# A change to a kernel

A Trainium2 kernel in Tile for eight cores. Each change is traced through the code before it is run; then its result is given, and at the end why.

## The reference

~~~python
import numpy as np
import jax
import jax.numpy as jnp
def _softmax(x, axis=-1):
    return jax.nn.softmax(x, axis=axis)
def _gelu(x):
    return jax.nn.gelu(x, approximate=True)
def _silu(x):
    return jax.nn.silu(x)
def _sigmoid(x):
    return jax.nn.sigmoid(x)
def _layernorm(x, axis=-1, eps=1e-05):
    m = jnp.mean(x, axis=axis, keepdims=True)
    v = jnp.var(x, axis=axis, keepdims=True)
    return (x - m) / jnp.sqrt(v + eps)
def _scatter_add(tgt, idx, src, axis=0):
    return tgt.at[idx].add(src)
def _segment_sum(src, seg, n):
    return jax.ops.segment_sum(src, seg, n)
kernel_name = 'mk_macaron_d1_jaxref_r8_598669'
def setup_float32(seed: int=0):
    np.random.seed(seed)
    _w = jnp.asarray
    def _L0_attn_setup():
        import jax, jax.numpy as jnp
        import numpy as np
        B_SZ, L, H, P = (4, 512, 128, 128)
        R_MIN, R_MAX, MAX_PHASE = (0.0, 1.0, 6.28)
        key = jax.random.key(0)
        ks = jax.random.split(key, 8)
        inputs = jax.random.normal(ks[0], (B_SZ, L, H), dtype=jnp.float32)
        u1 = jax.random.uniform(ks[1], (P,))
        nu = -0.5 * jnp.log(u1 * (R_MAX ** 2 - R_MIN ** 2) + R_MIN ** 2)
        nu_log = jnp.log(nu)
        u2 = jax.random.uniform(ks[2], (P,))
        theta_log = jnp.log(MAX_PHASE * u2)
        B_re = jax.random.normal(ks[3], (P, H)) * jnp.sqrt(0.5 / P)
        B_im = jax.random.normal(ks[4], (P, H)) * jnp.sqrt(0.5 / P)
        C_re = jax.random.normal(ks[5], (H, P)) * jnp.sqrt(1.0 / H)
        C_im = jax.random.normal(ks[6], (H, P)) * jnp.sqrt(1.0 / H)
        D = jax.random.normal(ks[7], (H,))
        diag_lambda = jnp.exp(-jnp.exp(nu_log) + 1j * jnp.exp(theta_log))
        gamma_log = jnp.log(jnp.sqrt(1.0 - jnp.abs(diag_lambda) ** 2))
        return {'inputs': inputs, 'nu_log': nu_log.astype(jnp.float32), 'theta_log': theta_log.astype(jnp.float32), 'B_re': B_re.astype(jnp.float32), 'B_im': B_im.astype(jnp.float32), 'C_re': C_re.astype(jnp.float32), 'C_im': C_im.astype(jnp.float32), 'D': D.astype(jnp.float32), 'gamma_log': gamma_log.astype(jnp.float32)}
    _L0_attn_in = _L0_attn_setup()
    def _L0_ffn_setup():
        import jax, jax.numpy as jnp
        import numpy as np
        DIM = 128
        HIDDEN = 512
        N_EXPERTS = 8
        K = 2
        TEMP = 1.0
        def _expert_ffn(xf, wa, ba, wb, bb):
            h = xf @ wa.T + ba
            h1, h2 = jnp.split(h, 2, axis=-1)
            h = jax.nn.silu(h1) * h2
            return h @ wb.T + bb
        key = jax.random.key(0)
        ks = jax.random.split(key, 7)
        s = 0.02
        x = jax.random.normal(ks[0], (4, 256, DIM), dtype=jnp.float32)
        router_w = jax.random.normal(ks[1], (N_EXPERTS, DIM), dtype=jnp.float32) * s
        router_b = jnp.zeros((N_EXPERTS,), dtype=jnp.float32)
        w1 = jax.random.normal(ks[2], (N_EXPERTS, 2 * HIDDEN, DIM), dtype=jnp.float32) * s
        b1 = jnp.zeros((N_EXPERTS, 2 * HIDDEN), dtype=jnp.float32)
        w2 = jax.random.normal(ks[3], (N_EXPERTS, DIM, HIDDEN), dtype=jnp.float32) * s
        b2 = jnp.zeros((N_EXPERTS, DIM), dtype=jnp.float32)
        return {'x': x, 'router_w': router_w, 'router_b': router_b, 'w1': w1, 'b1': b1, 'w2': w2, 'b2': b2}
    _L0_ffn_in = _L0_ffn_setup()
    _d = {'L0_attn_inputs': _L0_attn_in['inputs'], 'L0_attn_nu_log': _L0_attn_in['nu_log'], 'L0_attn_theta_log': _L0_attn_in['theta_log'], 'L0_attn_B_re': _L0_attn_in['B_re'], 'L0_attn_B_im': _L0_attn_in['B_im'], 'L0_attn_C_re': _L0_attn_in['C_re'], 'L0_attn_C_im': _L0_attn_in['C_im'], 'L0_attn_D': _L0_attn_in['D'], 'L0_attn_gamma_log': _L0_attn_in['gamma_log'], 'L0_ffn_router_w': _L0_ffn_in['router_w'], 'L0_ffn_router_b': _L0_ffn_in['router_b'], 'L0_ffn_w1': _L0_ffn_in['w1'], 'L0_ffn_b1': _L0_ffn_in['b1'], 'L0_ffn_w2': _L0_ffn_in['w2'], 'L0_ffn_b2': _L0_ffn_in['b2']}
    _x0 = _d['L0_attn_inputs']
    _d['L0_attn_inputs'] = jax.random.normal(jax.random.fold_in(jax.random.key(0), 1), (4, 1024, 128), dtype=_x0.dtype)
    del _x0
    return _d
def reference_float32(L0_attn_inputs, L0_attn_nu_log, L0_attn_theta_log, L0_attn_B_re, L0_attn_B_im, L0_attn_C_re, L0_attn_C_im, L0_attn_D, L0_attn_gamma_log, L0_ffn_router_w, L0_ffn_router_b, L0_ffn_w1, L0_ffn_b1, L0_ffn_w2, L0_ffn_b2):
    def _L0_attn_ref(inputs, nu_log, theta_log, B_re, B_im, C_re, C_im, D, gamma_log):
        import jax, jax.numpy as jnp
        import numpy as np
        B_SZ, L, H, P = (4, 512, 128, 128)
        R_MIN, R_MAX, MAX_PHASE = (0.0, 1.0, 6.28)
        batch_size, input_length, _ = inputs.shape
        Lambda = jnp.exp(-jnp.exp(nu_log) + 1j * jnp.exp(theta_log))
        Bmat = B_re + 1j * B_im
        Cmat = C_re + 1j * C_im
        gamma = jnp.exp(gamma_log)
        B_norm = Bmat * gamma[:, None]
        def apply_step(elem_i, elem_j):
            a_i, bu_i = elem_i
            a_j, bu_j = elem_j
            return (a_j * a_i, a_j * bu_i + bu_j)
        Ls = jnp.broadcast_to(Lambda, (batch_size, input_length, Lambda.shape[0]))
        Bu = jnp.einsum('ph,blh->blp', B_norm, inputs.astype(B_norm.dtype))
        _, xs = jax.lax.associative_scan(apply_step, (Ls, Bu), axis=1)
        Cx = jnp.einsum('hp,blp->blh', Cmat, xs).real
        Du = D * inputs
        return Cx + Du
    def _L0_ffn_ref(x, router_w, router_b, w1, b1, w2, b2):
        import jax, jax.numpy as jnp
        import numpy as np
        DIM = 128
        HIDDEN = 512
        N_EXPERTS = 8
        K = 2
        TEMP = 1.0
        def _expert_ffn(xf, wa, ba, wb, bb):
            h = xf @ wa.T + ba
            h1, h2 = jnp.split(h, 2, axis=-1)
            h = jax.nn.silu(h1) * h2
            return h @ wb.T + bb
        b, t, d = x.shape
        logits = (x @ router_w.T + router_b) / TEMP
        topk_val, topk_idx = jax.lax.top_k(logits, K)
        weights = jax.nn.softmax(topk_val, axis=-1)
        xf = x.reshape(-1, d)
        outs = jax.vmap(_expert_ffn, in_axes=(None, 0, 0, 0, 0))(xf, w1, b1, w2, b2)
        outs = jnp.transpose(outs, (1, 0, 2))
        idx = topk_idx.reshape(-1, K)
        gathered = jnp.take_along_axis(outs, idx[:, :, None], axis=1)
        combined = (gathered * weights.reshape(-1, K, 1)).sum(axis=1)
        return combined.reshape(b, t, d)
    x = L0_attn_inputs
    x = x + 0.5 * _L0_ffn_ref(_layernorm(x, axis=-1), L0_ffn_router_w, L0_ffn_router_b, L0_ffn_w1, L0_ffn_b1, L0_ffn_w2, L0_ffn_b2)
    x = x + _L0_attn_ref(_layernorm(x, axis=-1), L0_attn_nu_log, L0_attn_theta_log, L0_attn_B_re, L0_attn_B_im, L0_attn_C_re, L0_attn_C_im, L0_attn_D, L0_attn_gamma_log)
    x = x + 0.5 * _L0_ffn_ref(_layernorm(x, axis=-1), L0_ffn_router_w, L0_ffn_router_b, L0_ffn_w1, L0_ffn_b1, L0_ffn_w2, L0_ffn_b2)
    return x
_drawn_inputs = setup_float32
def setup_float32(seed=0):
    import zlib
    import numpy as np
    out = dict(_drawn_inputs(seed))
    spreads = {'L0_ffn_router_b': (0.0, 0.355), 'L0_ffn_b1': (0.0, 0.8), 'L0_ffn_b2': (0.0, 0.1)}
    factors = {'L0_ffn_w1': 8.0, 'L0_ffn_w2': 8.0}
    for name, (base, spread) in spreads.items():
        noise = np.random.default_rng([zlib.crc32(name.encode()), seed]).standard_normal(out[name].shape)
        drawn = base * np.exp(spread * noise) if base else spread * noise
        out[name] = jnp.asarray(drawn.astype(out[name].dtype))
    for name, factor in factors.items():
        out[name] = (out[name] * factor).astype(out[name].dtype)
    return out
def setup_inputs():
    return {k: jnp.asarray(v).astype(jnp.bfloat16) for k, v in setup_float32(0).items()}
def reference(**inputs):
    out = reference_float32(**{k: v.astype(jnp.float32) for k, v in inputs.items()})
    return jax.tree.map(lambda v: v.astype(jnp.bfloat16), out)
~~~

## The kernel

This version passes the check below. Parts that the changes do not touch are left out, as marked.

~~~python
import contextlib
import math
import concourse.bass as bass
from concourse import mybir
F32 = mybir.dt.float32
F16 = mybir.dt.float16
BF16 = mybir.dt.bfloat16
ACT = mybir.ActivationFunctionType
OP = mybir.AluOpType
AX = mybir.AxisListType
ET = mybir.EngineType
P = 128
Q = P - 1
E = 8
NB = 4
GROUPS = [list(range(8))]
MAGIC = 12582912.0
TRANSPOSES = ((1, (0,)), (1, (1, 2)), (2, (0, 1, 2, 3)), (1, (3, 4)), (1, (5, 6)), (1, (7,)), (2, (4, 5, 6, 7)))
POOL_TINY = 142
WARM = 10
URGENT = {-40: 0.75, -39: 0.5, -38: 1, -37: 0.5, -80: 1}
BOUNCE = ("r3",)
AHEAD = {"DVE": 100, "ACT": 300, "POOL": 200, "PE": 0}
XD = ("r0", "R1", "R3")
NORM_V = ("r0", "r1", "l0", "l2", "R0", "R1")
OFF1, OFF2 = (0, 2, 4, 6), (1, 3, 5)
FINE = {"PRM0": -4, "PRM3": 4, "P2OFFm0": 2.1, "PRm3": 4}
YLEAD, P2OFF, RPR, STEP1, STEP2 = 0.6, 1.1, -3, 8, 7
SLOTS = {"p1": 2, "p2": 2, "y": 1, "m": 3, "sl": 5, "hh": 5, "p2s": 3}
def bc(ap, d, n):
    ap = ap.unsqueeze(d)
    shape = list(ap.shape)
    shape[d] = n
    return ap.broadcast_to(shape)
def input_shard_spec():
    return {"L0_attn_inputs": (None, ("core_a", "core_b", "hbm"), None)}
class Plan:
    CROSS = 200
    LAT = {
        ("ACT", "DVE"): 152, ("ACT", "POOL"): 180, ("ACT", "PE"): 200, ("ACT", "ACT"): 135,
        ("DVE", "ACT"): 200, ("DVE", "POOL"): 155, ("DVE", "PE"): 195, ("DVE", "DVE"): 127,
        ("POOL", "ACT"): 110, ("POOL", "DVE"): 110, ("POOL", "PE"): 110, ("POOL", "POOL"): 106,
        ("PE", "PE"): 0,
    }
    FILL = 105
    def __init__(self):
        self.tasks, self.writers, self.at = [], {}, {}
        self.alloc, self.users, self.free = {}, {}, {}
    def add(self, opts, r=(), w=(), pr=0, ps=None):
        k = len(self.tasks)
        self.tasks.append((opts, tuple(r), tuple(w), pr, ps))
        for key in w:
            self.writers.setdefault(key, []).append(k)
        for key in set(r) | set(w):
            self.users.setdefault(key, []).append(k)
    def place(self):
        n = len(self.tasks)
        deps = []
        for k, (opts, r, w, pr, ps) in enumerate(self.tasks):
# ... lines 60 to 73 left out
        def slot_time(tag):
            best = None
            for h in holders[tag]:
                if h is None:
                    return 0
                us = self.users[h]
                if all(u in done for u in us):
                    t = max(done[u] for u in us) + self.CROSS
                    best = t if best is None else min(best, t)
            return best
# ... lines 84 to 126 left out
        self.order = sorted(order)
        return max(done.values())
def kernel(tc, ins, outs):
    nc = tc.nc
    out = outs[0]
    x_in = ins["L0_attn_inputs"]
    v, s, g, pe, sp = nc.vector, nc.scalar, nc.gpsimd, nc.tensor, nc.sync
    with contextlib.ExitStack() as st_:
        en = st_.enter_context
        const = en(tc.sbuf_pool(name="const", bufs=1))
        pools = {
            "sl": en(tc.sbuf_pool(name="psl", bufs=SLOTS["sl"])),
            "p2s": en(tc.sbuf_pool(name="pp2s", bufs=SLOTS["p2s"])),
            "hh": en(tc.sbuf_pool(name="phh", bufs=SLOTS["hh"])),
        }
        for tag in ("p1", "p2", "y", "m"):
            pools[tag] = en(tc.psum_pool(name="ps_" + tag, bufs=SLOTS[tag]))
        en(tc.manual_schedule(engines={ET.Pool, ET.SP, ET.PE, ET.Activation, ET.DVE}))
        pl_ = Plan()
        tl = {}
        def sb(key, shape, dt):
            tl[key] = const.tile(shape, dt, name=key.replace(".", "_"))
            return tl[key]
        def pe_cost(cols, n=1):
            return lambda t: cols / (1.2 if t < 7000 else 1.95) + n
        def act_cost(n, ptr=False, sbuf=False):
            return (93 if sbuf else 50) + n / 1.2 + (94 if ptr else 0)
        def dve(n, rate=0.96, extra=0):
            return 65 + n / rate + extra
        def add(eng, cost, fn, r=(), w=(), pr=0, ps=None):
            pl_.add([(eng, cost, fn)], r, w, pr, ps)
        s.preload_act_table(ACT.Exp)
        xb = sb("xb", [P, NB, P], BF16)
        xs = x_in[:, :, :].rearrange("b p d -> p b d")
        sp.dma_start(out=xb[:, 0:1], in_=xs[:, 0:1])
        rwn = sb("rwn", [E, P], BF16)
        vec = sb("vec", [P, 4], BF16)
        for i, k in enumerate(("nu_log", "theta_log", "gamma_log")):
            s.dma_start(out=vec[:, i : i + 1], in_=ins["L0_attn_" + k][:].unsqueeze(1))
        s.dma_start(out=rwn[:], in_=ins["L0_ffn_router_w"][:, :])
        rb = sb("rb", [E, 1], BF16)
        b2n = sb("b2n", [E, P], BF16)
        lrn = sb("lrn", [P, 4, P], BF16)
        pl_.at["x0"], pl_.at["rwn"], pl_.at["vec"] = 2200, 3800, 3400
        for i in range(1, NB):
            pl_.at[f"x{i}"] = 4500
        w1T, w2T = {}, {}
# ... lines 174 to 196 left out
        ident = sb("ident", [P, P], F32)
        cmat = sb("cmat", [P, P], BF16)
        x1t = sb("x1t", [P, 2, NB, P], F16)
        NI = P + 8
# ... lines 201 to 203 left out
        ident16 = sb("ident16", [P, P], F16)
# ... lines 205 to 207 left out
        def pool_dma(key, fn, pr):
            add("POOL", 531, fn, w=[key + "'"], pr=pr)
            add("DMA" + key, 2000, lambda: None, r=[key + "'"], w=[key], pr=pr)
# ... lines 211 to 215 left out
        def iotas():
            g.iota(io[:, :P], pattern=[[1, P]], base=0, channel_multiplier=0, allow_small_or_imprecise_dtypes=True)
            g.iota(io[:, P:], pattern=[[-128, 8]], base=128 * 7, channel_multiplier=0, allow_small_or_imprecise_dtypes=True)
        add("POOL", 260, iotas, w=["io"], pr=-94)
        pool_dma("b2n", lambda: g.dma_start(out=b2n[:], in_=ins["L0_ffn_b2"][:, :]), -93)
        add("POOL", 455, lambda: g.memset(x1t[:, 1], 1.0), w=["x1s1"], pr=-70)
        pool_dma("D", lambda: g.dma_start(out=vec[:, 3:4], in_=ins["L0_attn_D"][:].unsqueeze(1)), -72)
        for i, k in enumerate(("B_re", "B_im", "C_re", "C_im")):
            pool_dma("lrn" + str(i), lambda i=i, k=k: g.dma_start(out=lrn[:, i], in_=ins["L0_attn_" + k][:, :]), -71)
        add("DVE", 70, lambda: v.memset(nhalf[:], -0.5), w=["nhalf"], pr=-100)
# ... lines 226 to 229 left out
        add("DVE", 541, lambda: v.memset(x1t[:, 0], 1.0), w=["x1s0"], pr=-99)
        add("DVE", 135, lambda: v.tensor_copy(out=identb[:], in_=ident[:]), r=["ident"], w=["identb"], pr=-60)
        add("DVE", 135, lambda: v.tensor_copy(out=ident16[:], in_=ident[:]), r=["ident"], w=["ident16"], pr=-85)
        add("ACT", 947, lambda: s.activation(out=sel[:], in_=ident[:E, :E].unsqueeze(2).broadcast_to([E, E, P]), func=ACT.Copy), r=["ident"], w=["sel"], pr=-99)
        add("DVE", 135, lambda: v.tensor_scalar(out=rwf[:], in0=rwn[:], scalar1=0.5, scalar2=None, op0=OP.mult), r=["rwn"], w=["rwf0"], pr=-90)
        add("DVE", 135, lambda: v.tensor_scalar(out=rwf[:, :Q], in0=rwf[:, :Q], scalar1=rwf[:, Q:], scalar2=None, op0=OP.subtract), r=["rwf0"], w=["rwf1"], pr=-90)
        add("DVE", 70, lambda: v.tensor_scalar(out=rwf[:, Q:], in0=rb[:], scalar1=0.5, scalar2=None, op0=OP.mult), r=["rb", "rwf1"], w=["rwf"], pr=-90)
        def new(key, tag, shape, dt):
            tl[key] = pools[tag].tile(shape, dt, name=tag, tag=tag)
            return tl[key]
        def prw():
            pe.transpose(new("prw", "m", [P, E], F32)[:], rwf[:], ident[:E, :E])
        add("PE", 60, prw, r=["rwf", "ident"], w=["prw"], pr=-90, ps=("prw", "m"))
        add("DVE", 73, lambda: v.tensor_copy(out=rwT[:], in_=tl["prw"][:]), r=["prw"], w=["rwT"], pr=-90)
        warm = sb("warm", [P, 512], BF16)
        add("DVE", 141, lambda: v.memset(warm[:], 0.0), w=["warm"], pr=-101)
        def warm_up():
            t = new("wps", "m", [P, 512], F32)
            for _ in range(9):
                pe.matmul(t[:], lhsT=warm[:, :P], rhs=warm[:], start=True, stop=True)
        add("PE", 9 * 428, warm_up, r=["warm"], w=["wps"], pr=-200, ps=("wps", "m"))
        for i in range(WARM):
            key = f"wps{i}"
            add("PE", pe_cost(512), lambda key=key: pe.matmul(new(key, "m", [P, 512], F32)[:], lhsT=warm[:, :P], rhs=warm[:], start=True, stop=True), r=["warm", "wps"], w=[key], pr=900 + i, ps=(key, "m"))
        ex = sb("ex", [P, 3], F32)
        nnu = sb("nnu", [P, 2], F32)
        th = sb("th", [P, 1], F32)
        r0 = sb("r0", [P, 2, P], F32)
        r1 = sb("r1", [P, P], F32)
        wm = sb("wm", [P, 7], F32)
        ang = sb("ang", [P, 2, NI], F32)
        rnd = sb("rnd", [P, 2, NI], F32)
        trig = sb("trig", [P, 2, NI], F32)
        trg = sb("trg", [P, 2, P], F16)
        tr16 = sb("tr16", [P, 2, P], F16)
        wtab = sb("wtab", [P, 2, 16], F32)
        wc = sb("wc", [P, 2, E], F32)
        lrT = sb("lrT", [P, 6, P], BF16)
        dD = sb("dD", [P, P], F16)
        df = sb("df", [P, 1], F32)
        TP = -92
        add("ACT", 96, lambda: s.activation(out=ex[:], in_=vec[:, 0:3], func=ACT.Exp), r=["vec"], w=["ex"], pr=TP)
        def nnus():
            v.tensor_scalar(out=nnu[:, 0:1], in0=ex[:, 0:1], scalar1=-1.0, scalar2=None, op0=OP.mult)
            v.tensor_scalar(out=nnu[:, 1:2], in0=ex[:, 0:1], scalar1=128.0, scalar2=None, op0=OP.mult)
            v.tensor_scalar(out=th[:], in0=ex[:, 1:2], scalar1=1.0 / (2 * math.pi), scalar2=None, op0=OP.mult)
        add("DVE", 210, nnus, r=["ex"], w=["nnu"], pr=TP)
        def exps():
            s.activation(out=r1[:], in_=io[:, :P], func=ACT.Exp, bias=nnu[:, 0:1], scale=nnu[:, 0:1])
            s.activation(out=wm[:], in_=io[:, P : P + 7], func=ACT.Exp, bias=nnu[:, 1:2], scale=nnu[:, 0:1])
            s.preload_act_table_set("silu_and_others")
        add("ACT", 387 + 286 + 1283, exps, r=["nnu", "io"], w=["exps"], pr=TP)
        LP = -50
        add("POOL", 594, lambda: g.tensor_scalar(out=ang[:, 0], in0=io[:], scalar1=th[:], scalar2=None, op0=OP.mult), r=["nnu", "io"], w=["ang0"], pr=LP)
        add("POOL", 512, lambda: g.tensor_scalar(out=ang[:, 1], in0=ang[:, 0], scalar1=0.25, scalar2=None, op0=OP.add), r=["ang0"], w=["ang1"], pr=LP)
        add("POOL", 1079, lambda: g.tensor_scalar(out=rnd[:], in0=ang[:], scalar1=MAGIC, scalar2=MAGIC, op0=OP.add, op1=OP.subtract), r=["ang1"], w=["rnd"], pr=LP)
        add("POOL", 712, lambda: g.tensor_tensor(out=ang[:], in0=ang[:], in1=rnd[:], op=OP.subtract), r=["rnd"], w=["ang2"], pr=LP)
        add("ACT", 320, lambda: s.activation(out=trig[:], in_=ang[:], func=ACT.Sin, scale=6.283184), r=["ang2", "exps"], w=["trig"], pr=LP)
        add("POOL", 241, lambda: g.memset(r0[:], 0.0), w=["r0z"], pr=LP)
        add("POOL", 335, lambda: g.tensor_copy(out=r0[:, :, 1:], in_=r1[:, 0:1].unsqueeze(1).broadcast_to([P, 2, P - 1])), r=["r0z", "exps"], w=["r0"], pr=LP)
        add("POOL", 894, lambda: g.tensor_scalar(out=trg[:], in0=trig[:, :, :P], scalar1=ex[:, 2:3], scalar2=None, op0=OP.mult), r=["trig"], w=["trg"], pr=LP)
        add("POOL", 336, lambda: g.tensor_copy(out=tr16[:], in_=trig[:, :, :P]), r=["trig"], w=["tr16"], pr=LP)
        add("POOL", 55, lambda: g.memset(wtab[:], 0.0), w=["wtz"], pr=LP)
        add("POOL", 171, lambda: g.tensor_tensor(out=wtab[:, :, :7], in0=trig[:, :, P : P + 7], in1=bc(wm[:], 1, 2), op=OP.mult), r=["trig", "wtz"], w=["wtab"], pr=LP)
        add("POOL", 124, lambda: g.tensor_copy(out=df[:], in_=vec[:, 3:4]), r=["D"], w=["df"], pr=LP)
        add("POOL", 574, lambda: g.tensor_scalar(out=dD[:], in0=ident[:], scalar1=df[:], scalar2=None, op0=OP.mult), r=["df", "ident"], w=["dD"], pr=LP)
        pid = v.partition_id()
        add("DVE", 77, lambda: v.tensor_copy(out=wc[:], in_=wtab[:, :, bass.ds(7 - pid, E)]), r=["wtab"], w=["wc"], pr=LP)
        def plr():
            t = new("plr", "m", [P, 4, P], BF16)
            for i in range(4):
                pe.transpose(t[:, i], lrn[:, i], identb[:])
        add("PE", pe_cost(512, 4), plr, r=["lrn0", "lrn1", "lrn2", "lrn3", "identb"], w=["plr"], pr=LP, ps=("plr", "m"))
        add("ACT", 478, lambda: s.activation(out=lrT[:, 0:4], in_=tl["plr"][:], func=ACT.Copy), r=["plr"], w=["lrT"], pr=LP)
        add("POOL", 812, lambda: g.tensor_scalar(out=lrT[:, 4:6], in0=lrT[:, 2:4], scalar1=-1.0, scalar2=None, op0=OP.mult), r=["lrT"], w=["lrN"], pr=LP)
        def prep(e):
            for h in range(2):
                hs = slice(h * 512, h * 512 + 512)
                key, tag = f"pf{e}.{h}", f"p{h + 1}"
                def mm(key=key, tag=tag, hs=hs):
                    pe.matmul(new(key, tag, [P, 512], F32)[:], lhsT=cmat[:], rhs=w1T[e][:, hs], start=True, stop=True)
                add("PE", pe_cost(512), mm, r=[f"w1T{e}", "cmat"], w=[key], pr=e - 1.5, ps=(key, tag))
                pl_.add(
                    [
                        ("ACT", 478, lambda key=key, hs=hs: s.activation(out=w1f[:Q, e, hs], in_=tl[key][:Q], func=ACT.Copy)),
                        ("DVE", 598, lambda key=key, hs=hs: v.tensor_copy(out=w1f[:Q, e, hs], in_=tl[key][:Q])),
# ... lines 316 to 319 left out
                )
        def layernorm(n, src, skey, pr, dt=F32):
            st, mv = sb(n + ".st", [P, 6], F32), sb(n + ".mv", [P, 2], F32)
            ve, rs, nm, xn = sb(n + ".ve", [P, 1], F32), sb(n + ".rs", [P, 1], F32), sb(n + ".nm", [P, 1], F32), sb(n + ".xn", [P, P], dt)
            add("DVE", 202, lambda: v.bn_stats(out=st[:], in_=src()), r=[skey], w=[n + ".st"], pr=pr)
            add("DVE", 75, lambda: v.bn_aggr(out=mv[:], in_=st[:]), r=[n + ".st"], w=[n + ".mv"], pr=pr)
            add("POOL", POOL_TINY, lambda: g.tensor_tensor(out=ve[:], in0=mv[:, 1:2], in1=epst[:], op=OP.add), r=[n + ".mv", "epst"], w=[n + ".ve"], pr=pr)
            add("POOL", 505, lambda: g.tensor_tensor(out=rs[:], in0=ve[:], in1=nhalf[:, 0:1], op=OP.pow), r=[n + ".ve", "nhalf"], w=[n + ".rs"], pr=pr)
            if n not in NORM_V:
                add("POOL", 233, lambda: g.tensor_scalar(out=nm[:], in0=mv[:, 0:1], scalar1=rs[:], scalar2=-1.0, op0=OP.mult, op1=OP.mult), r=[n + ".rs"], w=[n + ".nm"], pr=pr)
                add("ACT", 387, lambda: s.activation(out=xn[:], in_=src(), func=ACT.Identity, scale=rs[:], bias=nm[:]), r=[n + ".nm", skey, "exps"], w=[n + ".xn"], pr=pr)
            else:
                add("DVE", 256, lambda: v.tensor_scalar(out=xn[:], in0=src(), scalar1=mv[:, 0:1], scalar2=rs[:], op0=OP.subtract, op1=OP.mult), r=[n + ".rs", skey], w=[n + ".xn"], pr=pr)
            idt, ikey = (ident, "ident") if dt == F32 else (ident16, "ident16")
            add("PE", pe_cost(256 if dt == F32 else 128), lambda: pe.transpose(new(n + ".pt", "m", [P, P], dt)[:], xn[:], idt[:]), r=[n + ".xn", ikey], w=[n + ".pt"], pr=pr, ps=(n + ".pt", "m"))
        def route(n, src, skey, x1_, x1key, pr):
# ... lines 336 to 343 left out
            def ml():
                pe.matmul(new(n + ".pl", "m", [P, E], F32)[:], lhsT=x32, rhs=rwT[:], start=True, stop=True)
            add("PE", 60, ml, r=[n + ".x32", "rwT"], w=[n + ".pl"], pr=pr, ps=(n + ".pl", "m"))
            add("DVE", 77, lambda: v.max(out=mx[:], in_=tl[n + ".pl"][:]), r=[n + ".pl"], w=[n + ".mx"], pr=pr)
            add("DVE", 130, lambda: v.tensor_scalar(out=sm[:], in0=mx[:, 0:1], scalar1=mx[:, 1:2], scalar2=-1.0, op0=OP.add, op1=OP.mult), r=[n + ".mx"], w=[n + ".sm"], pr=pr)
            add("ACT", 160, lambda: s.activation(out=tn[:], in_=tl[n + ".pl"][:], func=ACT.Tanh, scale=2.0, bias=sm[:]), r=[n + ".sm", n + ".pl", "exps"], w=[n + ".t0"], pr=pr)
            add("DVE", 138, lambda: v.tensor_scalar(out=mk[:], in0=tl[n + ".pl"][:], scalar1=mx[:, 1:2], scalar2=None, op0=OP.is_ge), r=[n + ".mx", n + ".pl"], w=[n + ".mk"], pr=pr + 0.01)
            add("DVE", 77, lambda: v.scalar_tensor_tensor(out=gt[:], in0=tn[:], scalar=1.0, in1=mk[:], op0=OP.add, op1=OP.mult), r=[n + ".t0", n + ".mk"], w=[n + ".gt"], pr=pr)
            add("PE", pe_cost(128), lambda: pe.transpose(new(n + ".pg", "m", [E, P], F16)[:], gt[:], ident16[:]), r=[n + ".gt", "ident16"], w=[n + ".pg"], pr=pr, ps=(n + ".pg", "m"))
            add("ACT", 158, lambda: s.activation(out=g16[:], in_=tl[n + ".pg"][:], func=ACT.Copy, scale=0.5), r=[n + ".pg"], w=[n + ".g16"], pr=pr)
            if n in BOUNCE:
                gd, gb = nc.dram_tensor(n + "gd", (E, P), F16, kind="Internal"), sb(n + ".gb", [P, E, P], F16)
# ... lines 356 to 369 left out
            for e0 in range(0, E, 4):
                key = n + f".pb{e0}"
                def mm(e0=e0, key=key):
                    t = new(key, "m", [P, 4, P], F32)
                    for j in range(4):
                        pe.matmul(t[:, j], lhsT=sel[:, e0 + j], rhs=g16[:], start=True, stop=True)
# ... lines 376 to 388 left out
                add(
                    "DVE",
                    332,
                    lambda e0=e0, gb=gb: v.tensor_tensor(out=xg[:, e0 : e0 + 4], in0=gb[:], in1=bc(x1_, 1, 4), op=OP.mult),
                    r=[n + f".gb{e0}", n + ".x1"],
                    w=[n + f".xg{e0}"],
                    pr=pr + 0.02,
                )
        def moe(n, rn, x1_, pr):
            for e in range(E):
                u = f"{n}.{e}"
                def m1(e=e, u=u):
                    t = new(u + ".p1", "p1", [P, 4, P], F32)
                    for j in range(4):
                        pe.matmul(t[:, j], lhsT=w1f[:, e, j * P : (j + 1) * P], rhs=x1_, start=True, stop=True)
                def m2(e=e, u=u):
                    t = new(u + ".p2", "p2", [P, 4, P], F32)
                    for j in range(4):
                        pe.matmul(t[:, j], lhsT=w1f[:, e, 512 + j * P : 512 + (j + 1) * P], rhs=tl[rn + ".xg"][:, e], start=True, stop=True)
                def my(e=e, u=u):
                    if e == 0:
                        y = new(n + ".y", "y", [P, P], F32)
                        pe.matmul(y[:], lhsT=tl[rn + ".g16"][:], rhs=b2n[:], start=True, stop=False)
                    y, hh = tl[n + ".y"], tl[u + ".hh"]
                    for j in range(4):
                        pe.matmul(y[:], lhsT=hh[:, j], rhs=w2T[e][:, j], start=False, stop=e == E - 1 and j == 3)
                q = pr + e + FINE.get("PR" + n, 0)
                add("PE", pe_cost(512, 4), m1, r=[f"w1f{e}.0", "b1row", rn + ".x1"], w=[u + ".p1"], pr=q, ps=(u + ".p1", "p1"))
                add("PE", pe_cost(512, 4), m2, r=[f"w1f{e}.1", "b1row", rn + f".xg{e // 4 * 4}"], w=[u + ".p2"], pr=q + FINE.get("P2OFF" + n, P2OFF), ps=(u + ".p2", "p2"))
                add("ACT", 478, lambda u=u: s.activation(out=new(u + ".sl", "sl", [P, 4, P], F16)[:], in_=tl[u + ".p1"][:], func=ACT.Silu), r=[u + ".p1", "exps"], w=[u + ".sl"], pr=q, ps=(u + ".sl", "sl"))
                if n != "m0" and e in (OFF1 if n[0] == "m" else OFF2):
                    add("ACT", 478, lambda u=u: s.activation(out=new(u + ".p2s", "p2s", [P, 4, P], F16)[:], in_=tl[u + ".p2"][:], func=ACT.Copy), r=[u + ".p2"], w=[u + ".p2s"], pr=q, ps=(u + ".p2s", "p2s"))
                    add(
                        "POOL",
                        1107,
                        lambda u=u: g.tensor_tensor(out=new(u + ".hh", "hh", [P, 4, P], F16)[:], in0=tl[u + ".p2s"][:], in1=tl[u + ".sl"][:], op=OP.mult),
                        r=[u + ".p2s", u + ".sl"],
                        w=[u + ".hh"],
                        pr=q,
                        ps=(u + ".hh", "hh"),
                    )
                else:
                    add(
                        "DVE",
                        602,
                        lambda u=u: v.tensor_tensor(out=new(u + ".hh", "hh", [P, 4, P], F16)[:], in0=tl[u + ".p2"][:], in1=tl[u + ".sl"][:], op=OP.mult),
                        r=[u + ".p2", u + ".sl"],
                        w=[u + ".hh"],
                        pr=q,
                        ps=(u + ".hh", "hh"),
                    )
                add(
                    "PE",
                    pe_cost(640 if e == 0 else 512, 4),
                    my,
                    r=[u + ".hh", f"w2T{e}", rn + ".g16", "b2n"],
                    w=[n + ".y"],
                    pr=q - FINE.get("YLEAD" + n, YLEAD),
                    ps=(n + ".y", "y") if e == 0 else None,
                )
        def resid(n, yn, src, skey, dt, pr):
            o = sb(n, [P, P], dt)
            add("DVE", 202, lambda: v.scalar_tensor_tensor(out=o[:], in0=tl[yn][:], scalar=0.5, in1=src(), op0=OP.mult, op1=OP.add), r=[yn, skey], w=[n], pr=pr)
            return o
        every = [sb(f"every{i}", [16, P], F32) for i in range(NB)]
        ends = [sb(f"ends{i}", [2, P], F32) for i in range(NB)]
        oev = [sb(f"oev{i}", [P, 8 * P], BF16) for i in range(NB)]
        box = {}
        def lru(i, x1, xkey, pr):
            n = f"l{i}"
            layernorm(n, lambda: x1[:], xkey, pr, dt=F16)
            x16, u16 = sb(n + ".x16", [P, P], F16), sb(n + ".u16", [P, 2, P], F16)
            mc, ms, vv = sb(n + ".mc", [P, 2, P], F16), sb(n + ".ms", [P, 2, P], F16), sb(n + ".vv", [P, 2, P], F16)
            z, zf = sb(n + ".z", [P, 2, P], F32), sb(n + ".zf", [P, 2, P], F16)
            a1, a2, tq, q = sb(n + ".a1", [P, 8, 2], F32), sb(n + ".a2", [P, 8, 2], F32), sb(n + ".tq", [P, 8, 2], F32), sb(n + ".q", [P, 2], F32)
            zc, zs = sb(n + ".zc", [P, 2, P], F16), sb(n + ".zs", [P, 2, P], F16)
            x2 = sb(f"x2_{i}", [P, P], F32)
            add("ACT", 158, lambda: s.activation(out=x16[:], in_=tl[n + ".pt"][:], func=ACT.Copy), r=[n + ".pt"], w=[n + ".x16"], pr=pr)
            def mu():
                t = new(n + ".pu", "m", [P, 2, P], F32)
                for c in range(2):
                    pe.matmul(t[:, c], lhsT=lrT[:, c], rhs=x16[:], start=True, stop=True)
            add("PE", pe_cost(256, 2), mu, r=[n + ".x16", "lrT"], w=[n + ".pu"], pr=pr, ps=(n + ".pu", "m"))
            add("ACT", 264, lambda: s.activation(out=u16[:], in_=tl[n + ".pu"][:], func=ACT.Copy), r=[n + ".pu"], w=[n + ".u16"], pr=pr)
            add("DVE", 202, lambda: v.tensor_tensor(out=mc[:], in0=u16[:], in1=bc(trg[:, 1], 1, 2), op=OP.mult), r=[n + ".u16", "trg"], w=[n + ".mc"], pr=pr)
            add("DVE", 202, lambda: v.tensor_tensor(out=ms[:], in0=u16[:], in1=bc(trg[:, 0], 1, 2), op=OP.mult), r=[n + ".u16", "trg"], w=[n + ".ms"], pr=pr)
            def fv():
                v.tensor_tensor(out=vv[:, 0], in0=mc[:, 0], in1=ms[:, 1], op=OP.add)
                v.tensor_tensor(out=vv[:, 1], in0=mc[:, 1], in1=ms[:, 0], op=OP.subtract)
            add("DVE", 270, fv, r=[n + ".mc", n + ".ms"], w=[n + ".vv"], pr=pr)
            def fz():
                v.tensor_tensor_scan(
                    out=z[:].rearrange("p a t -> p (a t)"),
                    data0=r0[:].rearrange("p a t -> p (a t)"),
                    data1=vv[:].rearrange("p a t -> p (a t)"),
                    initial=0.0,
                    op0=OP.mult,
                    op1=OP.add,
                )
            add("DVE", 582, fz, r=[n + ".vv", "r0"], w=[n + ".z"], pr=pr)
            add("PE", pe_cost(256), lambda: pe.transpose(new(n + ".pn", "m", [2, P], F32)[:], z[:, :, P - 1], ident[:]), r=[n + ".z", "ident"], w=[n + ".pn"], pr=pr, ps=(n + ".pn", "m"))
            add("ACT", 158, lambda: s.activation(out=ends[i][:], in_=tl[n + ".pn"][:], func=ACT.Copy), r=[n + ".pn"], w=[n + ".ends"], pr=pr)
            def send():
                cc = box["cc"]
                inc = cc.remote_dma_broadcast_einops(every[i][:], ends[i][:], remote_sem=cc.sems[i], repeat="R p f -> S (R p) f")
                cc.wait_inc(cc.sems[i], inc, acquire=[every[i][:]])
            add("POOL", 100, send, r=[n + ".ends", "cc"], w=[n + ".sent"], pr=pr)
            add(f"NET{i}", 3000, lambda: None, r=[n + ".sent"], w=[n + ".ev"], pr=pr)
            def mq():
                t = new(n + ".pq", "m", [P, 8, 2], F32)
                pe.transpose(t[:].rearrange("p c k -> p (c k)"), every[i][:], ident[:16, :16])
            add("PE", 70, mq, r=[n + ".ev"], w=[n + ".pq"], pr=pr, ps=(n + ".pq", "m"))
            add("DVE", 85, lambda: v.tensor_tensor(out=a1[:], in0=tl[n + ".pq"][:], in1=bc(wc[:, 1], 2, 2), op=OP.mult), r=[n + ".pq", "wc"], w=[n + ".a1"], pr=pr)
            add("DVE", 85, lambda: v.tensor_tensor(out=a2[:], in0=tl[n + ".pq"][:], in1=bc(wc[:, 0], 2, 2), op=OP.mult), r=[n + ".pq", "wc"], w=[n + ".a2"], pr=pr)
            def ft():
                v.tensor_tensor(out=tq[:, :, 0:1], in0=a1[:, :, 0:1], in1=a2[:, :, 1:2], op=OP.subtract)
                v.tensor_tensor(out=tq[:, :, 1:2], in0=a1[:, :, 1:2], in1=a2[:, :, 0:1], op=OP.add)
            add("DVE", 155, ft, r=[n + ".a1", n + ".a2"], w=[n + ".tq"], pr=pr)
            add("DVE", 85, lambda: v.tensor_reduce(out=q[:], in_=tq[:].rearrange("p c k -> p k c"), op=OP.add, axis=AX.X), r=[n + ".tq"], w=[n + ".q"], pr=pr)
            for a in range(2):
                add(
                    "DVE",
                    263,
                    lambda a=a: v.scalar_tensor_tensor(out=zf[:, a], in0=r1[:], scalar=q[:, a : a + 1], in1=z[:, a], op0=OP.mult, op1=OP.add),
                    r=[n + ".q", n + ".z", "exps"],
                    w=[n + f".zf{a}"],
                    pr=pr,
                )
            add("DVE", 202, lambda: v.tensor_tensor(out=zc[:], in0=zf[:], in1=bc(tr16[:, 1], 1, 2), op=OP.mult), r=[n + ".zf0", n + ".zf1", "tr16"], w=[n + ".zc"], pr=pr)
            add("DVE", 202, lambda: v.tensor_tensor(out=zs[:], in0=zf[:], in1=bc(tr16[:, 0], 1, 2), op=OP.mult), r=[n + ".zf0", n + ".zf1", "tr16"], w=[n + ".zs"], pr=pr)
            def mo():
                t = new(n + ".pc", "m", [P, P], F32)
                cre, ncre, ncim = lrT[:, 2], lrT[:, 4], lrT[:, 5]
                pe.matmul(t[:], lhsT=x16[:], rhs=dD[:], start=True, stop=False)
                pe.matmul(t[:], lhsT=zc[:, 0], rhs=cre, start=False, stop=False)
                pe.matmul(t[:], lhsT=zc[:, 1], rhs=ncim, start=False, stop=False)
                pe.matmul(t[:], lhsT=zs[:, 1], rhs=ncre, start=False, stop=False)
                pe.matmul(t[:], lhsT=zs[:, 0], rhs=ncim, start=False, stop=True)
            add("PE", pe_cost(640, 5), mo, r=[n + ".zc", n + ".zs", "lrN", "dD"], w=[n + ".pc"], pr=pr, ps=(n + ".pc", "m"))
            add("DVE", 202, lambda: v.tensor_tensor(out=x2[:], in0=tl[n + ".pc"][:], in1=x1[:], op=OP.add), r=[n + ".pc", xkey], w=[f"x2_{i}"], pr=pr)
            return x2
        def open_cc():
            box["cc"] = en(tc.collective(replica_groups=GROUPS, shared_outs=[t[:] for t in every + oev], sems=2 * NB))
        add("POOL", 1100, open_cc, r=["loaded"], w=["cc"], pr=50)
        for e in range(E):
            prep(e)
        for i in range(NB):
            src = lambda i=i: xb[:, i]
            route(f"r{i}", src, f"x{i}", x1t[:, 0, i], "x1s0", -80 + i if i == 0 else RPR + STEP1 * (i - 1))
        for i in range(NB):
            moe(f"m{i}", f"r{i}", x1t[:, 0, i], STEP1 * i)
        for i in range(NB):
            x1 = resid(f"x1_{i}", f"m{i}.y", lambda i=i: xb[:, i], f"x{i}", F32, -40 + i)
            x2 = lru(i, x1, f"x1_{i}", -40 + i)
            route(f"R{i}", lambda x2=x2: x2[:], f"x2_{i}", x1t[:, 1, i], "x1s1", -40 + i)
            moe(f"M{i}", f"R{i}", x1t[:, 1, i], STEP1 * 3 + 8 + STEP2 * i)
            o = resid(f"o{i}", f"M{i}.y", lambda x2=x2: x2[:], f"x2_{i}", BF16, -40 + i)
            def fin(i=i, o=o):
                cc = box["cc"]
                inc = cc.remote_dma_broadcast_einops(oev[i][:], o[:], remote_sem=cc.sems[NB + i], repeat="R (a b) f -> S (R a) (b f)", sizes={"a": 16, "b": 8})
                cc.wait_inc(cc.sems[NB + i], inc, acquire=[oev[i][:]])
                sp.dma_start(out=out[i].rearrange("(r a b) d -> (r a) (b d)", r=8, b=8), in_=oev[i][:])
            add("POOL", 100, fin, r=[f"o{i}", "cc"], w=[f"fin{i}"], pr=-40 + i)
# ... lines 552 to 556 left out
~~~

## The check

Each version is built for the chip and then run in the instruction-level simulator with its race detector on. The run must end, and the outputs must be finite and agree with the reference within bounds. A version can fail by a data race, a semaphore race, a deadlock, NaN or inf, wrong values, a read of memory that it has not written, or a refusal by the build. The simulator fills memory that was never written with NaN and refuses most reads of bytes that still belong to an earlier tile. Tile gives a tile its slot at its first write; tiles of one tag take their slots in the order in which the code first writes them, while other ready work may be reordered; a deadlock over slots is found when the kernel is built.

## Change 1, to the kernel above

~~~diff
--- before.py
+++ after.py
@@ -24,9 +24,9 @@
 XD = ("r0", "R1", "R3")
 NORM_V = ("r0", "r1", "l0", "l2", "R0", "R1")
 OFF1, OFF2 = (0, 2, 4, 6), (1, 3, 5)
-FINE = {"PRM0": -4, "PRM3": 4, "P2OFFm0": 2.1, "PRm3": 4}
+FINE = {"PRM0": 0, "PRM3": 4, "P2OFFm0": 2.1, "PRm3": 4}
 YLEAD, P2OFF, RPR, STEP1, STEP2 = 0.6, 1.1, -3, 8, 7
-SLOTS = {"p1": 2, "p2": 2, "y": 1, "m": 3, "sl": 5, "hh": 5, "p2s": 3}
+SLOTS = {"p1": 2, "p2": 2, "y": 1, "m": 3, "sl": 5, "hh": 8, "p2s": 3}
 def bc(ap, d, n):
     ap = ap.unsqueeze(d)
     shape = list(ap.shape)
@@ -148,7 +148,7 @@
             tl[key] = const.tile(shape, dt, name=key.replace(".", "_"))
             return tl[key]
         def pe_cost(cols, n=1):
-            return lambda t: cols / (1.2 if t < 7000 else 1.95) + n
+            return lambda t: cols / (1.2 if t < 4700 else 1.95) + n
         def act_cost(n, ptr=False, sbuf=False):
             return (93 if sbuf else 50) + n / 1.2 + (94 if ptr else 0)
         def dve(n, rate=0.96, extra=0):
@@ -262,8 +262,9 @@
         trig = sb("trig", [P, 2, NI], F32)
         trg = sb("trg", [P, 2, P], F16)
         tr16 = sb("tr16", [P, 2, P], F16)
-        wtab = sb("wtab", [P, 2, 16], F32)
-        wc = sb("wc", [P, 2, E], F32)
+        wtab = sb("wtab", [P, 2, 16, 2], F32)
+        wc = sb("wc", [P, 2, E, 2], F32)
+        t16 = sb("t16", [P, 2, P], F16)
         lrT = sb("lrT", [P, 6, P], BF16)
         dD = sb("dD", [P, P], F16)
         df = sb("df", [P, 1], F32)
@@ -290,11 +291,17 @@
         add("POOL", 894, lambda: g.tensor_scalar(out=trg[:], in0=trig[:, :, :P], scalar1=ex[:, 2:3], scalar2=None, op0=OP.mult), r=["trig"], w=["trg"], pr=LP)
         add("POOL", 336, lambda: g.tensor_copy(out=tr16[:], in_=trig[:, :, :P]), r=["trig"], w=["tr16"], pr=LP)
         add("POOL", 55, lambda: g.memset(wtab[:], 0.0), w=["wtz"], pr=LP)
-        add("POOL", 171, lambda: g.tensor_tensor(out=wtab[:, :, :7], in0=trig[:, :, P : P + 7], in1=bc(wm[:], 1, 2), op=OP.mult), r=["trig", "wtz"], w=["wtab"], pr=LP)
+        def wtabs():
+            for a in range(2):
+                g.tensor_tensor(out=wtab[:, a, :7, a], in0=trig[:, 1, P : P + 7], in1=wm[:], op=OP.mult)
+            g.tensor_tensor(out=wtab[:, 1, :7, 0], in0=trig[:, 0, P : P + 7], in1=wm[:], op=OP.mult)
+            g.tensor_scalar(out=wtab[:, 0, :7, 1], in0=wtab[:, 1, :7, 0], scalar1=-1.0, scalar2=None, op0=OP.mult)
+        add("POOL", 620, wtabs, r=["trig", "wtz"], w=["wtab"], pr=LP)
+        add("POOL", 600, lambda: g.tensor_tensor(out=t16[:], in0=trig[:, :, :P], in1=bc(r1[:], 1, 2), op=OP.mult), r=["trig", "exps"], w=["t16"], pr=LP)
         add("POOL", 124, lambda: g.tensor_copy(out=df[:], in_=vec[:, 3:4]), r=["D"], w=["df"], pr=LP)
         add("POOL", 574, lambda: g.tensor_scalar(out=dD[:], in0=ident[:], scalar1=df[:], scalar2=None, op0=OP.mult), r=["df", "ident"], w=["dD"], pr=LP)
         pid = v.partition_id()
-        add("DVE", 77, lambda: v.tensor_copy(out=wc[:], in_=wtab[:, :, bass.ds(7 - pid, E)]), r=["wtab"], w=["wc"], pr=LP)
+        add("DVE", 77, lambda: v.tensor_copy(out=wc[:], in_=wtab[:, :, bass.ds(7 - pid, E), :]), r=["wtab"], w=["wc"], pr=LP)
         def plr():
             t = new("plr", "m", [P, 4, P], BF16)
             for i in range(4):
@@ -450,8 +457,8 @@
             o = sb(n, [P, P], dt)
             add("DVE", 202, lambda: v.scalar_tensor_tensor(out=o[:], in0=tl[yn][:], scalar=0.5, in1=src(), op0=OP.mult, op1=OP.add), r=[yn, skey], w=[n], pr=pr)
             return o
-        every = [sb(f"every{i}", [16, P], F32) for i in range(NB)]
-        ends = [sb(f"ends{i}", [2, P], F32) for i in range(NB)]
+        every = [sb(f"every{i}", [16, P], F16) for i in range(NB)]
+        ends = [sb(f"ends{i}", [2, P], F16) for i in range(NB)]
         oev = [sb(f"oev{i}", [P, 8 * P], BF16) for i in range(NB)]
         box = {}
         def lru(i, x1, xkey, pr):
@@ -459,10 +466,10 @@
             layernorm(n, lambda: x1[:], xkey, pr, dt=F16)
             x16, u16 = sb(n + ".x16", [P, P], F16), sb(n + ".u16", [P, 2, P], F16)
             mc, ms, vv = sb(n + ".mc", [P, 2, P], F16), sb(n + ".ms", [P, 2, P], F16), sb(n + ".vv", [P, 2, P], F16)
-            z, zf = sb(n + ".z", [P, 2, P], F32), sb(n + ".zf", [P, 2, P], F16)
-            a1, a2, tq, q = sb(n + ".a1", [P, 8, 2], F32), sb(n + ".a2", [P, 8, 2], F32), sb(n + ".tq", [P, 8, 2], F32), sb(n + ".q", [P, 2], F32)
+            z, cq = sb(n + ".z", [P, 2, P], F16), sb(n + ".cq", [P, 4, P], F16)
+            qp, q = sb(n + ".qp", [P, 2, 16], F32), sb(n + ".q", [P, 2], F32)
             zc, zs = sb(n + ".zc", [P, 2, P], F16), sb(n + ".zs", [P, 2, P], F16)
-            x2 = sb(f"x2_{i}", [P, P], F32)
+            x1p, x2 = sb(n + ".x1p", [P, P], F32), sb(f"x2_{i}", [P, P], F32)
             add("ACT", 158, lambda: s.activation(out=x16[:], in_=tl[n + ".pt"][:], func=ACT.Copy), r=[n + ".pt"], w=[n + ".x16"], pr=pr)
             def mu():
                 t = new(n + ".pu", "m", [P, 2, P], F32)
@@ -486,7 +493,7 @@
                     op1=OP.add,
                 )
             add("DVE", 582, fz, r=[n + ".vv", "r0"], w=[n + ".z"], pr=pr)
-            add("PE", pe_cost(256), lambda: pe.transpose(new(n + ".pn", "m", [2, P], F32)[:], z[:, :, P - 1], ident[:]), r=[n + ".z", "ident"], w=[n + ".pn"], pr=pr, ps=(n + ".pn", "m"))
+            add("PE", pe_cost(128), lambda: pe.transpose(new(n + ".pn", "m", [2, P], F16)[:], z[:, :, P - 1], ident16[:]), r=[n + ".z", "ident16"], w=[n + ".pn"], pr=pr, ps=(n + ".pn", "m"))
             add("ACT", 158, lambda: s.activation(out=ends[i][:], in_=tl[n + ".pn"][:], func=ACT.Copy), r=[n + ".pn"], w=[n + ".ends"], pr=pr)
             def send():
                 cc = box["cc"]
@@ -494,28 +501,8 @@
                 cc.wait_inc(cc.sems[i], inc, acquire=[every[i][:]])
             add("POOL", 100, send, r=[n + ".ends", "cc"], w=[n + ".sent"], pr=pr)
             add(f"NET{i}", 3000, lambda: None, r=[n + ".sent"], w=[n + ".ev"], pr=pr)
-            def mq():
-                t = new(n + ".pq", "m", [P, 8, 2], F32)
-                pe.transpose(t[:].rearrange("p c k -> p (c k)"), every[i][:], ident[:16, :16])
-            add("PE", 70, mq, r=[n + ".ev"], w=[n + ".pq"], pr=pr, ps=(n + ".pq", "m"))
-            add("DVE", 85, lambda: v.tensor_tensor(out=a1[:], in0=tl[n + ".pq"][:], in1=bc(wc[:, 1], 2, 2), op=OP.mult), r=[n + ".pq", "wc"], w=[n + ".a1"], pr=pr)
-            add("DVE", 85, lambda: v.tensor_tensor(out=a2[:], in0=tl[n + ".pq"][:], in1=bc(wc[:, 0], 2, 2), op=OP.mult), r=[n + ".pq", "wc"], w=[n + ".a2"], pr=pr)
-            def ft():
-                v.tensor_tensor(out=tq[:, :, 0:1], in0=a1[:, :, 0:1], in1=a2[:, :, 1:2], op=OP.subtract)
-                v.tensor_tensor(out=tq[:, :, 1:2], in0=a1[:, :, 1:2], in1=a2[:, :, 0:1], op=OP.add)
-            add("DVE", 155, ft, r=[n + ".a1", n + ".a2"], w=[n + ".tq"], pr=pr)
-            add("DVE", 85, lambda: v.tensor_reduce(out=q[:], in_=tq[:].rearrange("p c k -> p k c"), op=OP.add, axis=AX.X), r=[n + ".tq"], w=[n + ".q"], pr=pr)
-            for a in range(2):
-                add(
-                    "DVE",
-                    263,
-                    lambda a=a: v.scalar_tensor_tensor(out=zf[:, a], in0=r1[:], scalar=q[:, a : a + 1], in1=z[:, a], op0=OP.mult, op1=OP.add),
-                    r=[n + ".q", n + ".z", "exps"],
-                    w=[n + f".zf{a}"],
-                    pr=pr,
-                )
-            add("DVE", 202, lambda: v.tensor_tensor(out=zc[:], in0=zf[:], in1=bc(tr16[:, 1], 1, 2), op=OP.mult), r=[n + ".zf0", n + ".zf1", "tr16"], w=[n + ".zc"], pr=pr)
-            add("DVE", 202, lambda: v.tensor_tensor(out=zs[:], in0=zf[:], in1=bc(tr16[:, 0], 1, 2), op=OP.mult), r=[n + ".zf0", n + ".zf1", "tr16"], w=[n + ".zs"], pr=pr)
+            add("DVE", 202, lambda: v.tensor_tensor(out=zc[:], in0=z[:], in1=bc(tr16[:, 1], 1, 2), op=OP.mult), r=[n + ".z", "tr16"], w=[n + ".zc"], pr=pr + 0.1)
+            add("DVE", 202, lambda: v.tensor_tensor(out=zs[:], in0=z[:], in1=bc(tr16[:, 0], 1, 2), op=OP.mult), r=[n + ".z", "tr16"], w=[n + ".zs"], pr=pr + 0.1)
             def mo():
                 t = new(n + ".pc", "m", [P, P], F32)
                 cre, ncre, ncim = lrT[:, 2], lrT[:, 4], lrT[:, 5]
@@ -524,8 +511,22 @@
                 pe.matmul(t[:], lhsT=zc[:, 1], rhs=ncim, start=False, stop=False)
                 pe.matmul(t[:], lhsT=zs[:, 1], rhs=ncre, start=False, stop=False)
                 pe.matmul(t[:], lhsT=zs[:, 0], rhs=ncim, start=False, stop=True)
-            add("PE", pe_cost(640, 5), mo, r=[n + ".zc", n + ".zs", "lrN", "dD"], w=[n + ".pc"], pr=pr, ps=(n + ".pc", "m"))
-            add("DVE", 202, lambda: v.tensor_tensor(out=x2[:], in0=tl[n + ".pc"][:], in1=x1[:], op=OP.add), r=[n + ".pc", xkey], w=[f"x2_{i}"], pr=pr)
+            add("PE", pe_cost(640, 5), mo, r=[n + ".zc", n + ".zs", n + ".x16", "lrN", "dD"], w=[n + ".pc"], pr=pr + 0.1, ps=(n + ".pc", "m"))
+            add("DVE", 202, lambda: v.tensor_tensor(out=x1p[:], in0=tl[n + ".pc"][:], in1=x1[:], op=OP.add), r=[n + ".pc", xkey], w=[n + ".x1p"], pr=pr + 0.1)
+            def mq():
+                t = new(n + ".pq", "m", [P, 16], F16)
+                pe.transpose(t[:], every[i][:], ident16[:16, :16])
+            add("PE", 70, mq, r=[n + ".ev", "ident16"], w=[n + ".pq"], pr=pr, ps=(n + ".pq", "m"))
+            add("DVE", 100, lambda: v.tensor_tensor(out=qp[:], in0=bc(tl[n + ".pq"][:], 1, 2), in1=wc[:].rearrange("p a c k -> p a (c k)"), op=OP.mult), r=[n + ".pq", "wc"], w=[n + ".qp"], pr=pr)
+            add("DVE", 100, lambda: v.tensor_reduce(out=q[:], in_=qp[:], op=OP.add, axis=AX.X), r=[n + ".qp"], w=[n + ".q"], pr=pr)
+            for a, cs in enumerate((lrT[:, 2:6:3], lrT[:, 4:6])):
+                add("DVE", 140, lambda a=a, cs=cs: v.tensor_scalar(out=cq[:, 2 * a : 2 * a + 2], in0=cs, scalar1=q[:, a : a + 1], scalar2=None, op0=OP.mult), r=[n + ".q", "lrT", "lrN"], w=[n + f".cq{a}"], pr=pr)
+            def mc_():
+                t = new(n + ".pd", "m", [P, P], F32)
+                for a, j in ((1, 0), (0, 1), (0, 2), (1, 3)):
+                    pe.matmul(t[:], lhsT=t16[:, a], rhs=cq[:, j], start=j == 0, stop=j == 3)
+            add("PE", pe_cost(512, 4), mc_, r=[n + ".cq0", n + ".cq1", "t16"], w=[n + ".pd"], pr=pr, ps=(n + ".pd", "m"))
+            add("DVE", 202, lambda: v.tensor_tensor(out=x2[:], in0=tl[n + ".pd"][:], in1=x1p[:], op=OP.add), r=[n + ".pd", n + ".x1p"], w=[f"x2_{i}"], pr=pr)
             return x2
         def open_cc():
             box["cc"] = en(tc.collective(replica_groups=GROUPS, shared_outs=[t[:] for t in every + oev], sems=2 * NB))
~~~

### Trace

1. Hunks in order.
 - `FINE["PRM0"]` goes from -4 to 0 and `SLOTS["hh"]` from 5 to 8: plan priorities and SBUF tag hh.
 - `pe_cost` changes its time threshold: plan estimate only.
 - `wtab` becomes [P,2,16,2], `wc` becomes [P,2,8,2], and `t16` [P,2,P] F16 is new.
 - The one Pool product for `wtab` becomes `wtabs`, a `t16` product is added on Pool, and the `wc` copy gains a dim.
 - `every` and `ends` become F16.
 - `z` becomes F16; `zf, a1, a2, tq` go; `cq`, `qp` and `x1p` come.
 - The `pn` transpose is F16 with `ident16`.
 - The carry chain and `zf` are removed; `zc, zs` now read `z`.
 - `mo` gains a read and moves to pr+0.1, `x1p` follows it, `mq` is rewritten, and `qp`, `q`, `cq`, `mc_` (tag m, `pd`) and a new `x2` follow.

2. Slots and space. hh tiles are [P,4,P] F16, 1024 bytes per partition, so three more cost 3 KiB. The new constants add a few KiB in all against about 208 KiB usable. PSUM slots stay 2+2+1+3 = 8, one bank each; `pd` is [P,P] F32, 512 bytes, inside a bank.

3. Could the new priorities make a slot cycle? M0's q was 24+8-4 = 28 at e=0 and is now 32, ending at 39. m3 runs 24+4 = 28 to 35. Tag y has one slot, and both my chains need it. A cycle would need M0's hh tiles to fill the tag while m3 holds y and lacks hh. The change separates M0 from m3 and raises hh to 8, both of which lower that pressure. `slot_time` returns a time only when a slot has no holder or all users of a holder are done, so the plan does not hand out a slot that is still in use. The picking lines of `place` are left out, so the cycle is not excluded line by line; nothing printed produces one.

4. Does `wtabs` fill the table that the old formula used? Old: a1 = e·cos and a2 = e·sin; re = e0·cos − e1·sin, im = e1·cos + e0·sin. New, by loop: a=0 writes `wtab[:,0,:7,0]` = cos·wm, a=1 writes `wtab[:,1,:7,1]` = cos·wm. Then `[:,1,:7,0]` = sin·wm and `[:,0,:7,1]` = −sin·wm. Row 0 is (cos, −sin), row 1 is (sin, cos). Signs agree. `trig` index 1 is cosine because `ang[:,1]` adds 0.25 turns.

5. Are entries 7..15 written, and is the fourth Pool instruction ordered after the third? The memset covers all of `wtab`, and `wtabs` reads "wtz". The fourth instruction reads bytes that the third wrote, in the same partitions; Tile tracks that RAW by tile access and emits the wait. The Trainium skill's GPSIMD page says core k serves the same 16 partitions of each instruction, so no other core's bytes are involved here.

6. Dynamic slice: `wtab[:, :, bass.ds(7 - pid, E), :]`. pid 0 reads 7..14, all zero; pid 3 reads 4..11, whose entries 4,5,6 are ranks 0,1,2; pid 7 reads 0..7. All lie inside 16. Entry j holds base 896−128j; for pid 3, rank 2, j=6 gives 128·1, plus the bias nnu[1] as before. Weights are unchanged in meaning.

7. The ends path. `z[:, :, P-1]` is [P,2] F16, transposed by `ident16` into a [2,P] F16 PSUM tile; dtypes match, as transposes need. The output run is 128 elements, even and unit step, so the paired-word rule for 2-byte transposes on the skill's PSUM page holds. ACT copies it to `ends[i]` F16, so the broadcast source and `every[i]` share a dtype and no DMA cast arises. "S (R p) f" with R=8, p=2 fills 16 rows at index 2R+p.

8. Who orders the read of `every`? `mq` reads n+".ev", fed by NET and `send`, where `wait_inc(..., acquire=[every[i][:]])` stays. The semaphore indices i and NB+i are unchanged. Each core's send depends only on its own pn chain, not on `mq`, so cores do not wait in a ring.

9. `mq` output is [P,16] F16, 16 even elements; input [16,P] with `ident16[:16,:16]`. `bc(tl[...][:],1,2)` is [P,2,16] with one PSUM input; `wc` flattened is [P,2,16] in SBUF, order (c k), the same 2R+p. `qp` F32, reduced over X to q[P,2] F32: no low-precision sum here.

10. Is the F16 scan output a fault? `vv` was already F16 and `r0` F32; only the stored output narrows. `z` previously fed `zf`, F16 as well, so storage rounding moves earlier. VectorE computes in fp32 internally, so the recurrence is not seen to be narrowed. Whether the builder objects to an F16 scan output is not shown; this remains a small doubt.

11. `cq`: `lrT[:, 2:6:3]` picks 2 and 5, i.e. cre and ncim; `lrT[:, 4:6]` picks ncre, ncim. cq = q0·cre, q0·ncim, q1·ncre, q1·ncim. `mc_` pairs (1,0) cos·cre·q0, (0,1) sin·ncim·q0, (0,2) sin·ncre·q1, (1,3) cos·ncim·q1. The old `mo` took zc0·cre, zc1·ncim, zs1·ncre, zs0·ncim. With zf = r1·q + z the r1·q part is exactly these four, with `t16` = trig·r1. The sum splits linearly and matches.

12. Group flags in `mc_`: the first pass has j=0 with start, the second and third neither, the last j=3 stop. `pc` and `pd` have separate tiles, and the skill's PSUM page warns that start clears bits across a bank; here each bank holds one live tile of tag m, so neither group clears the other.

13. New reads and writers: `t16` is written from "trig" and "exps" (r1), and `mc_` reads "t16". "lrN" writes `lrT[:,4:6]`, and both cq tasks name lrT and lrN. `x1p` is written from `pc` and `x1`, and `x2` reads n+".x1p". `x1p` uses one PSUM and one SBUF input, as does `x2`. Removed keys zf0, zf1, a1, a2 and tq have no remaining reader in the printed lines.

14. Order: `mo` at pr+0.1 can run before `mq`, holding a tag m slot until `x1p` reads it, and that read needs no network. So no slot waits on the remote data through `pc`. Name `mc_` does not shadow the tile `mc`.

15. Range: |λ| < 1, `t16` shrinks, and z and q are of moderate size; F16 neither overflows nor loses more than a bf16 output tolerates. Routing from x2 could flip near ties, but operands upstream were already F16.

16. Weighing: no certain fault was found. The riskiest rewritten access is `mq`'s read of `every` into `pq`, from which `qp` is made, closed by `acquire=[every[i][:]]` and the (c k) order. Left over are the F16 scan output and the unseen plan lines. The forecast is a pass.

Verdict before the run: it passes the check (chance of passing: 82 in 100).

### Result

The version passed the check.

## Why change 1 passed

A near version gave wrong values:

~~~text
AssertionError: relative error 6.396306e-01 > 2e-2
assert 0.63963061254201 < 0.02
~~~

From that version to this one (the hunks that bear on the fault; 3 others are left out):

~~~diff
--- before.py
+++ after.py
@@ -140,6 +140,5 @@
             "hh": en(tc.sbuf_pool(name="phh", bufs=SLOTS["hh"])),
         }
-        yb = en(tc.psum_pool(name="ps_y", bufs=1)).tile([P, 4, P], F32, name="yb")
-        for tag in ("p1", "p2", "m"):
+        for tag in ("p1", "p2", "y", "m"):
             pools[tag] = en(tc.psum_pool(name="ps_" + tag, bufs=SLOTS[tag]))
         en(tc.manual_schedule(engines={ET.Pool, ET.SP, ET.PE, ET.Activation, ET.DVE}))
@@ -236,10 +235,5 @@
         add("DVE", 135, lambda: v.tensor_scalar(out=rwf[:, :Q], in0=rwf[:, :Q], scalar1=rwf[:, Q:], scalar2=None, op0=OP.subtract), r=["rwf0"], w=["rwf1"], pr=-90)
         add("DVE", 70, lambda: v.tensor_scalar(out=rwf[:, Q:], in0=rb[:], scalar1=0.5, scalar2=None, op0=OP.mult), r=["rb", "rwf1"], w=["rwf"], pr=-90)
-        turn = {"y": 0, "pc": 2}
         def new(key, tag, shape, dt):
-            if tag in turn:
-                tl[key] = yb[:, turn[tag]]
-                turn[tag] ^= 1
-                return tl[key]
             tl[key] = pools[tag].tile(shape, dt, name=tag, tag=tag)
             return tl[key]
@@ -422,8 +416,8 @@
                     if e == 0:
                         y = new(n + ".y", "y", [P, P], F32)
-                        pe.matmul(y, lhsT=tl[rn + ".g16"][:], rhs=b2n[:], start=True, stop=False, skip_group_check=True)
+                        pe.matmul(y[:], lhsT=tl[rn + ".g16"][:], rhs=b2n[:], start=True, stop=False)
                     y, hh = tl[n + ".y"], tl[u + ".hh"]
                     for j in range(4):
-                        pe.matmul(y, lhsT=hh[:, j], rhs=w2T[e][:, j], start=False, stop=e == E - 1 and j == 3, skip_group_check=True)
+                        pe.matmul(y[:], lhsT=hh[:, j], rhs=w2T[e][:, j], start=False, stop=e == E - 1 and j == 3)
                 q = pr + e + FINE.get("PR" + n, 0)
                 add("PE", pe_cost(512, 4), m1, r=[f"w1f{e}.0", "b1row", rn + ".x1"], w=[u + ".p1"], pr=q, ps=(u + ".p1", "p1"))
@@ -511,12 +505,13 @@
             add("DVE", 202, lambda: v.tensor_tensor(out=zs[:], in0=z[:], in1=bc(tr16[:, 0], 1, 2), op=OP.mult), r=[n + ".z", "tr16"], w=[n + ".zs"], pr=pr + 0.1)
             def mo():
-                t = new(n + ".pc", "pc", [P, P], F32)
+                t = new(n + ".pc", "m", [P, P], F32)
                 cre, ncre, ncim = lrT[:, 2], lrT[:, 4], lrT[:, 5]
-                pe.matmul(t, lhsT=x16[:], rhs=dD[:], start=True, stop=False, skip_group_check=True)
-                pe.matmul(t, lhsT=zc[:, 0], rhs=cre, start=False, stop=False, skip_group_check=True)
-                pe.matmul(t, lhsT=zc[:, 1], rhs=ncim, start=False, stop=False, skip_group_check=True)
-                pe.matmul(t, lhsT=zs[:, 1], rhs=ncre, start=False, stop=False, skip_group_check=True)
-                pe.matmul(t, lhsT=zs[:, 0], rhs=ncim, start=False, stop=False, skip_group_check=True)
-            add("PE", pe_cost(640, 5), mo, r=[n + ".zc", n + ".zs", n + ".x16", "lrN", "dD"], w=[n + ".pc"], pr=pr + 0.1, ps=(n + ".pc", "pc"))
+                pe.matmul(t[:], lhsT=x16[:], rhs=dD[:], start=True, stop=False)
+                pe.matmul(t[:], lhsT=zc[:, 0], rhs=cre, start=False, stop=False)
+                pe.matmul(t[:], lhsT=zc[:, 1], rhs=ncim, start=False, stop=False)
+                pe.matmul(t[:], lhsT=zs[:, 1], rhs=ncre, start=False, stop=False)
+                pe.matmul(t[:], lhsT=zs[:, 0], rhs=ncim, start=False, stop=True)
+            add("PE", pe_cost(640, 5), mo, r=[n + ".zc", n + ".zs", n + ".x16", "lrN", "dD"], w=[n + ".pc"], pr=pr + 0.1, ps=(n + ".pc", "m"))
+            add("DVE", 202, lambda: v.tensor_tensor(out=x1p[:], in0=tl[n + ".pc"][:], in1=x1[:], op=OP.add), r=[n + ".pc", xkey], w=[n + ".x1p"], pr=pr + 0.1)
             def mq():
                 t = new(n + ".pq", "m", [P, 16], F16)
@@ -528,9 +523,9 @@
                 add("DVE", 140, lambda a=a, cs=cs: v.tensor_scalar(out=cq[:, 2 * a : 2 * a + 2], in0=cs, scalar1=q[:, a : a + 1], scalar2=None, op0=OP.mult), r=[n + ".q", "lrT", "lrN"], w=[n + f".cq{a}"], pr=pr)
             def mc_():
-                t = tl[n + ".pc"]
+                t = new(n + ".pd", "m", [P, P], F32)
                 for a, j in ((1, 0), (0, 1), (0, 2), (1, 3)):
-                    pe.matmul(t, lhsT=t16[:, a], rhs=cq[:, j], start=False, stop=j == 3, skip_group_check=True)
-            add("PE", pe_cost(512, 4), mc_, r=[n + ".cq0", n + ".cq1", "t16", n + ".pc"], w=[n + ".pd"], pr=pr)
-            add("DVE", 202, lambda: v.tensor_tensor(out=x2[:], in0=tl[n + ".pc"], in1=x1[:], op=OP.add), r=[n + ".pd", n + ".pc", xkey], w=[f"x2_{i}"], pr=pr)
+                    pe.matmul(t[:], lhsT=t16[:, a], rhs=cq[:, j], start=j == 0, stop=j == 3)
+            add("PE", pe_cost(512, 4), mc_, r=[n + ".cq0", n + ".cq1", "t16"], w=[n + ".pd"], pr=pr, ps=(n + ".pd", "m"))
+            add("DVE", 202, lambda: v.tensor_tensor(out=x2[:], in0=tl[n + ".pd"][:], in1=x1p[:], op=OP.add), r=[n + ".pd", n + ".x1p"], w=[f"x2_{i}"], pr=pr)
             return x2
         def open_cc():
~~~

The easiest break was PSUM accumulation. The carry product in `mc_` adds to what `mo` produced long before, because `q` waits for the remote `every[i]`. Here `mo` closes its own group in `pc`, `x1p` takes it out to SBUF, and `mc_` opens a fresh group in `pd` (`start=j == 0`). `y` has its own pool.

The near version put two `y` regions and two `pc` regions of 512 bytes each into the single tile `yb`, one 2 KiB bank. `my` and `mo` both issued `start=True` there, with `skip_group_check=True`. The rule is from the Trainium skill's PSUM page: `first_mm` clears the written bits of the whole bank in the quadrants written, so the next matmul without it overwrites any other open group. A `mo` during another block's eight-expert `y` chain thus drops the earlier experts and the bias term. Any start between `mo` and `mc_` makes `mc_` overwrite `pc`. The results stay finite and wrong, which fits `relative error 6.396306e-01 > 2e-2`.

The message names no tile, so which groups collided is likely rather than shown. The page says the chip raises no error either; on the chip this was not run.

The trace in hindsight. Step 12 decided it: "each bank holds one live tile of tag m, so neither group clears the other". It names the mechanism, and step 2's recount of 2+2+1+3 = 8 banks agrees.

Step 8 is false in "Each core's send depends only on its own pn chain": `send` also reads "cc", which `open_cc` writes after "loaded". No ring follows.

Step 15 is false in "operands upstream were already F16": before the change `z`, `ends` and `every` were `F32`; `x16`, `u16`, `mc`, `ms`, `vv`, `zf`, `zc` and `zs` were already F16, so the sentence is too broad rather than wholly wrong.

The pass settles step 10's doubt about the F16 scan output and step 15's about routing near ties, for these inputs. Step 3 rested on the left-out lines of `place`, and step 15 partly on those of `route`.

To carry over. When accumulation groups that stay open across other work are packed into one PSUM bank, list every matmul with `start=True` and every PE transpose into that bank and check that none falls between a group's first and last matmul in the same quadrants; disjoint columns do not protect them.
